# A change to a kernel

A Trainium2 kernel in raw Bass for eight cores. Each change is traced through the code before it is run; then its result is given, and at the end why.

## The inputs

From the reference program:

~~~python
kernel_name = 'mk_sandwich_d1_jaxref_1024_7ab660'
~~~

The reference program's inputs, by name, type and shape, before any split over the cores:

~~~text
L0_attn_x: float32 [8, 2048, 1024]
L0_attn_Wq: float32 [1024, 1024]
L0_attn_bq: float32 [1024]
L0_attn_Wk: float32 [1024, 1024]
L0_attn_bk: float32 [1024]
L0_attn_Wv: float32 [1024, 1024]
L0_attn_bv: float32 [1024]
L0_attn_Wo: float32 [1024, 1024]
L0_attn_bo: float32 [1024]
L0_ffn_ln1_g: float32 [1024]
L0_ffn_ln1_b: float32 [1024]
L0_ffn_ln2_g: float32 [1024]
L0_ffn_ln2_b: float32 [1024]
L0_ffn_Wq: float32 [1024, 1024]
L0_ffn_bq: float32 [1024]
L0_ffn_Wk: float32 [1024, 1024]
L0_ffn_bk: float32 [1024]
L0_ffn_Wv: float32 [1024, 1024]
L0_ffn_bv: float32 [1024]
L0_ffn_Wp: float32 [1024, 1024]
L0_ffn_bp: float32 [1024]
L0_ffn_gate_W: float32 [1024, 8]
L0_ffn_gate_b: float32 [8]
L0_ffn_exp_W1: float32 [8, 1024, 4096]
L0_ffn_exp_b1: float32 [8, 4096]
L0_ffn_exp_W2: float32 [8, 4096, 1024]
L0_ffn_exp_b2: float32 [8, 1024]
~~~

## The kernel

This version passes the check below. Parts that the changes do not touch are left out, as marked.

~~~python
import numpy as np
import ml_dtypes
from contextlib import ExitStack
import concourse.bass as bass
import concourse.mybir as mybir
from concourse.alu_op_type import AluOpType as OP
import concourse.bass_utils as bass_utils
F32 = mybir.dt.float32
BF16 = mybir.dt.bfloat16
I32 = mybir.dt.int32
AF = mybir.ActivationFunctionType
AX = mybir.AxisListType
D = 1024
T = 2048
NT = 16
NKC = 8
NPAIR = 8
NE = 8
LN_EPS = 1e-5
NEG = -1.0e9
UNIT0 = [0, 32, 96, 192]
N_UNIT = 320
CONV = [0, 1, 2, 3, 4, 5, 8, 9, 10, 11, 12, 13]
PACE = [10 * n // 3 for n in range(168)]
RING = 7
GROUPS = [("T", 0, 0, 0, 4), ("K", 0, 0, 0, 8), ("V", 0, 0, 0, 8), ("Q", 0, 0, 0, 8), ("T", 0, 1, 0, 4)]
# ... lines 27 to 42 left out
DONE = {}
# ... lines 44 to 46 left out
    DONE[_k, _a, _s] = _n
    DONE[_k, _a, _s, _i] = _n
N_GROUP = _n
BESIDE = {(0, 0): [("K", 0, 1), ("V", 0, 1), ("Q", 0, 1), ("T", 0, 2)],
# ... lines 51 to 57 left out
TAIL = [("O", 1, 3), ("T", 2, 2), ("L", 2, 2), ("T", 2, 3), ("L", 2, 3)]
COUNT = {"K": 8, "V": 8, "Q": 8, "O": 8, "T": 4, "B": 2, "L": 1}
STEPS = {"K": 8, "V": 8, "Q": 8, "O": 8, "T": 2, "B": 8, "L": 4}
H_SLOT = [[0, 1, 3, 4], [4, 2, 0, 1], [1, 1, 1, 1]]
Q_SLOT = [[2, 0, 1, 3], [3, 4, 2, 0]]
def share(a, qs, k):
    total = sum(COUNT[g[0]] * STEPS[g[0]] for g in BESIDE[a, qs])
    units = 8 * (4 * qs + 4) - 4
    return min(total, total * (k + 1) // units)
def context_step(i):
    return max(i + 2, 5 + i // 2)
NV = 39
TRASH = T
FAR = 1.0e6
def build_nc():
    nc = bass.Bass("TRN2", target_bir_lowering=False)
    def din(name, shape, dt=F32):
        return nc.dram_tensor(name, shape, dt, kind="ExternalInput").ap()
# ... lines 76 to 91 left out
    out_h = nc.dram_tensor("out", [T, D], F32, kind="ExternalOutput").ap()
    x1s_h = nc.dram_tensor("x1s", [T, D], F32, kind="Internal").ap()
    u_h = nc.dram_tensor("u_rows", [T + 128, D], F32, kind="Internal").ap()
    h2_h = nc.dram_tensor("h2_rows", [T + 128, D], BF16, kind="Internal").ap()
    web_h = nc.dram_tensor("web", [(NE - 1) * 6 * 128, 8192], BF16, kind="Internal").ap()
    wb_h = [nc.dram_tensor("wb%d" % i, [128, NKC * D], BF16, kind="Internal").ap() for i in range(5)]
    x_r = x_h.rearrange("(t p) d -> t p d", p=128)
    out_r = out_h.rearrange("(t p) d -> t p d", p=128)
    x1s_r = x1s_h.rearrange("(t p) d -> t p d", p=128)
    with ExitStack() as ctx:
        def sbt(name, shape, dt):
            return ctx.enter_context(nc.sbuf_tensor(name, shape, dt))
        def psb(name, shape, dt):
            return ctx.enter_context(nc.psum_tensor(name, shape, dt))
        def sem(name):
            return ctx.enter_context(nc.semaphore(name))
        identb = sbt("IDB", [128, 128], BF16)[:]
        MASK = sbt("MASK", [128, 128], BF16)
        PPB = sbt("PPB", [128, 80], F32)
        GWSB = sbt("GWSB", [128, 64], BF16)
        GB = sbt("GB", [128, 8], F32)
        LG = sbt("LG", [128, 128], F32)
        ST = sbt("ST", [128, 48], F32)
        XM = sbt("XM", [128, 16], F32)
        XR2 = sbt("XR2", [128, 32], F32)
        att_ctx = ExitStack()
        def sba(name, shape, dt):
            return att_ctx.enter_context(nc.sbuf_tensor(name, shape, dt))
        KT = sba("KT", [128, 16384], BF16)
        VT = sba("VT", [128, 16384], BF16)
        WS = [None, None, None]
        for i in (0, 2, 1):
            WS[i] = sba("WS%d" % i, [128, 8192], BF16)
        SL = [sba("SL%d" % i, [128, 4096], BF16) for i in range(5)]
        PR = [sba("PR%d" % i, [128, 1024], BF16) for i in range(RING)]
        Z = [sba("Z%d" % i, [128, 4096], BF16) for i in range(2)]
        ONE = sba("ONE", [128, 64], BF16)
        RB = sba("RB", [128, 512], F32)
        BOB = sba("BOB", [128, 1024], F32)
        X = [sba("X%d" % i, [128, 1024], F32) for i in range(2)]
        Y = [sba("Y%d" % i, [128, 1024], F32) for i in range(2)]
        att_ctx.close()
        exp_ctx = ExitStack()
        def sbx(name, shape, dt):
            return exp_ctx.enter_context(nc.sbuf_tensor(name, shape, dt))
        UPP = sbx("UPP", [128, 128], BF16)
        ONES = sbx("ONES", [128, 128], BF16)
        RC = sbx("RC", [128, 480], F32)
        B1A = sbx("B1A", [128, 256], F32)
        OH = sbx("OH", [128, 256], F32)
        RW = sbx("RW", [128, 512], F32)
        MB = sbx("MB", [128, 128], BF16)
        SLI = sbx("SLI", [128, 96], I32)
        WIX = sbx("WIX", [128, NV * 6], I32)
        WJX = sbx("WJX", [128, NV * 4], I32)
        BIX = sbx("BIX", [128, NV], I32)
        VOH = sbx("VOH", [128, NV * 8], F32)
        SB = sbx("SB", [128, 192], BF16)
        IOB = sbx("IOB", [128, 192], BF16)
        WF = sbx("WF", [128, 64], F32)
        META = sbx("META", [128, 2 * NV], I32)
# ... lines 153 to 156 left out
        W1C = [W1P[c // 2][:, (c % 2) * 4096:(c % 2) * 4096 + 4096] for c in range(6)] + [w[:] for w in W1S]
        W2C = [W2P[c // 2][:, (c % 2) * 4096:(c % 2) * 4096 + 4096] for c in range(6)] + [w[:] for w in W2S]
        MID = sbx("MID", [128, 2 * 4096], BF16)
        XG = [sbx("XG%d" % i, [128, 1024], BF16) for i in range(4)]
        XT = [sbx("XT%d" % i, [128, 1024], BF16) for i in range(2)]
        YS = [sbx("YS%d" % i, [128, 1024], F32) for i in range(2)]
# ... lines 163 to 168 left out
        cS = psb("cS", [128, 512], F32)
        fb = [psb("fb%d" % i, [128, 512], F32) for i in range(2)]
        banks = [sc[0][:, 0:512], sc[0][:, 512:1024], sc[1][:, 0:512], sc[1][:, 512:1024], cV[:], cS[:], fb[0][:], fb[1][:]]
        XL = [X[tt % 2][:] if tt < 12 else SL[3 + (tt - 12) // 2][:].bitcast(F32)[:, (tt % 2) * 1024:(tt % 2) * 1024 + 1024]
              for tt in range(NT)]
        FX = [W1C[tt // 2].bitcast(F32)[:, (tt % 2) * 1024:(tt % 2) * 1024 + 1024] for tt in range(NT)]
        FU = [W2C[tt // 2].bitcast(F32)[:, (tt % 2) * 1024:(tt % 2) * 1024 + 1024] for tt in range(NT)]
        banksb = [b.bitcast(BF16) for b in banks]
# ... lines 177 to 187 left out
        EPS = ST[:, 24:25]
# ... lines 189 to 197 left out
        METAF = META[:].bitcast(F32)
        AH = [YS[0][:].bitcast(BF16), YS[1][:].bitcast(BF16)]
        HT = B2B[:].bitcast(BF16)[:, 0:32 * NV]
        BV = MID[:, 0:5 * 32 * NV]
        d_const = sem("d_const")
        d_gw = sem("d_gw")
        d_x = [sem("d_x%d" % i) for i in range(4)]
        d_ws = [sem("d_ws%d" % i) for i in range(3)]
        d_wl = [sem("d_wl%d" % i) for i in range(3)]
        d_cw = [sem("d_cw%d" % i) for i in range(5)]
        d_bob = sem("d_bob")
        d_x1s = [sem("d_x1s0"), sem("d_x1s1")]
        d_route = sem("d_route")
        d_zero = sem("d_zero")
        d_cv = [sem("d_cv0"), sem("d_cv1")]
        d_ust = [sem("d_ust0"), sem("d_ust1")]
        d_xl = [sem("d_xl%d" % i) for i in range(4)]
        d_h2 = sem("d_h2")
        d_xg = [sem("d_xg%d" % i) for i in range(4)]
        d_w1 = [sem("d_w1_%d" % i) for i in range(8)]
        d_w2 = [sem("d_w2_%d" % i) for i in range(8)]
# ... lines 219 to 226 left out
        v_z = sem("v_z")
# ... lines 228 to 230 left out
        v_x1 = sem("v_x1")
        v_u = sem("v_u")
# ... lines 233 to 243 left out
        t_f = sem("t_f")
# ... lines 245 to 249 left out
        t_h = sem("t_h")
# ... lines 251 to 256 left out
        s_gelu = sem("s_gelu")
# ... lines 258 to 260 left out
        W_K, W_V, W_Q, W_O = [0, 1], [1, 2], [2, 0], [0, 1]
        XR = [X[0], X[1], Y[0], Y[1]]
        def sp(q):
            q.dma_start(out=identb, in_=identb_h).then_inc(d_const, 16)
            for tt in range(4):
                q.dma_start(out=XR[tt][:], in_=x_r[tt]).then_inc(d_x[tt], 16)
            q.dma_start(out=PPB[:], in_=pp_h).then_inc(d_const, 16)
            q.dma_start(out=MASK[:], in_=mask_h).then_inc(d_const, 16)
            q.dma_start(out=GB[:], in_=gb_h.partition_broadcast(128)).then_inc(d_const, 16)
            for tt in range(4, NT):
                q.wait_ge(v_z, tt - 3)
                q.dma_start(out=XR[tt % 4][:], in_=x_r[tt]).then_inc(d_x[tt % 4], 16)
            q.wait_ge(v_set, 1)
            for k in range(2):
                q.dma_start(out=u_h[TRASH:TRASH + 128, k * 512:(k + 1) * 512], in_=RB[:]).then_inc(d_zero, 16)
            q.dma_start(out=h2_h[TRASH:TRASH + 128, :], in_=RB[:].bitcast(BF16)).then_inc(d_zero, 16)
            q.dma_start(out=BOB[:], in_=abo_h.partition_broadcast(128)).then_inc(d_bob, 16)
            for sl in range(2):
                q.wait_ge(v_z, 13 + sl)
                q.dma_start(out=X[sl][:], in_=x_r[sl]).then_inc(d_x[sl], 16)
            q.wait_ge(d_cw[0], 16)
            q.wait_ge(t_f, DONE["K", 0, 3])
            q.dma_start(out=WS[0][:], in_=wb_h[0]).then_inc(d_wl[0], 16)
            q.wait_ge(d_cw[1], 16)
            q.wait_ge(t_f, DONE["V", 0, 3])
            q.dma_start(out=WS[1][:], in_=wb_h[1]).then_inc(d_wl[1], 16)
            q.wait_ge(d_cw[2], 16)
            q.wait_ge(t_f, DONE["Q", 0, 3])
            q.dma_start(out=WS[2][:], in_=wb_h[2]).then_inc(d_wl[2], 16)
            for tt in range(NT):
                sl = tt % 2
                if tt == 14:
                    q.wait_ge(d_cw[3], 16)
                    q.wait_ge(t_f, DONE["O", 0, 3, 3])
                    q.dma_start(out=WS[0][:], in_=wb_h[3]).then_inc(d_wl[0], 16)
                q.wait_ge(v_x1, tt + 1)
                q.dma_start(out=x1s_r[tt], in_=X[sl][:]).then_inc(d_x1s[sl], 16)
                if 1 <= tt < NT - 1:
                    q.wait_ge(v_z, 16 + tt)
                    q.wait_ge(d_x1s[1 - sl], 16 * ((tt - 1) // 2 + 1))
                    q.dma_start(out=X[1 - sl][:], in_=x_r[tt + 1]).then_inc(d_x[1 - sl], 16)
            q.wait_ge(v_f, DONE["O", 0, 3])
            q.dma_start(out=BOB[:], in_=fbp_h.partition_broadcast(128)).then_inc(d_bob, 16)
            for sl in range(2):
                q.wait_ge(v_z, 31 + sl)
                q.wait_ge(d_x1s[sl], 16 * 8)
                q.dma_start(out=X[sl][:], in_=x1s_r[sl]).then_inc(d_x[sl], 16)
            q.wait_ge(d_cw[4], 16)
            q.wait_ge(t_f, DONE["K", 1, 3])
            q.dma_start(out=WS[1][:], in_=wb_h[4]).then_inc(d_wl[1], 16)
            for tt in range(NT):
                sl = tt % 2
                if tt == 13:
                    q.wait_ge(t_c, 2 * N_UNIT)
                    q.dma_start(out=UPP[:], in_=upper_h).then_inc(d_route, 16)
                    q.dma_start(out=RC[:], in_=rc_h).then_inc(d_route, 16)
                    q.dma_start(out=B1A[:], in_=eb1_h).then_inc(d_route, 16)
                if tt == 8:
                    for k in range(4):
                        q.wait_ge(t_f, DONE["O", 1, k // 2])
                        q.dma_start(out=XL[12 + k], in_=x1s_r[12 + k]).then_inc(d_xl[k], 16)
                q.wait_ge(v_u, tt + 1)
                q.dma_start(out=u_h[tt * 128:(tt + 1) * 128, :], in_=XL[tt]).then_inc(d_ust[sl], 16)
                if 1 <= tt < 11:
                    q.wait_ge(v_z, 32 + tt)
                    q.wait_ge(d_ust[1 - sl], 16 * ((tt - 1) // 2 + 1))
                    q.dma_start(out=X[1 - sl][:], in_=x1s_r[tt + 1]).then_inc(d_x[1 - sl], 16)
                q.wait_ge(v_z, 33 + tt)
                q.dma_start(out=h2_h[tt * 128:(tt + 1) * 128, :],
                            in_=Z[(tt // 4) % 2][:, (tt % 4) * 1024:(tt % 4 + 1) * 1024]).then_inc(d_h2, 16)
            q.wait_ge(t_h, NV * 32)
            for tt in range(NT):
                q.dma_start(out=FX[tt], in_=x1s_r[tt]).then_inc(d_fx, 16)
            q.wait_ge(t_y, NV * 8)
            q.wait_ge(d_add, 16 * NV)
            for tt in range(NT):
                q.dma_start(out=FU[tt], in_=u_h[tt * 128:(tt + 1) * 128, :]).then_inc(d_fu[tt], 16)
            for tt in range(NT):
                q.wait_ge(v_out, tt + 1)
                q.dma_start(out=out_r[tt], in_=FX[tt]).then_inc(d_out, 16)
            q.wait_ge(d_out, 16 * NT)
        def pool(g):
            for tt in range(4):
                g.wait_ge(d_x[tt], 16)
            g.dma_start(out=wslot(0), in_=wsrc(aW["k"])).then_inc(d_ws[0], 16)
            g.dma_start(out=wslot(1), in_=wsrc(aW["v"])).then_inc(d_ws[1], 16)
# ... lines 347 to 371 left out
            def load_first(w_h, chunk, signal, c):
                for h in range(2):
                    g.dma_start(out=chunk[:, h * 2048:(h + 1) * 2048],
                                in_=w_h[c * 256:(c + 1) * 256, :].rearrange("(p h) x -> h p x", h=2)[h]).then_inc(signal, 16)
            def load_pair(v, j, pair, signal):
                at = v * 6 + j
                g.indirect_dma_start(out=pair[:], out_offset=None, in_=web_h,
                                     in_offset=bass.IndirectOffsetOnAxis(ap=WIX[:, at:at + 1], axis=0),
                                     bounds_check=last_row, oob_is_err=False).then_inc(signal, 16)
            def load_f32(v, w_h, c, chunk, signal):
                for h in range(2):
                    at = v * 4 + 2 * (c - 6) + h
                    g.indirect_dma_start(out=chunk[:, h * 2048:(h + 1) * 2048], out_offset=None, in_=w_h,
                                         in_offset=bass.IndirectOffsetOnAxis(ap=WJX[:, at:at + 1], axis=0),
                                         bounds_check=last_f32, oob_is_err=False).then_inc(signal, 16)
            def load_w1(v, c):
                if c == 0 and v <= 7:
                    for k in range(2):
                        g.wait_ge(d_cv[k], 16 * 12 * v)
                if c < 6:
                    g.wait_ge(t_h, (v - 1) * 32 + 4 * c + 8)
                    load_pair(v, c // 2, W1P[c // 2], d_w1[c])
                else:
                    g.wait_ge(t_h, (v - 1) * 32 + 4 * c + 4)
                    load_f32(v, w1_h, c, W1C[c], d_w1[c])
            def load_w2(v, c):
                if c < 6:
                    g.wait_ge(t_y, (v - 1) * 8 + c + 2)
                    load_pair(v, 3 + c // 2, W2P[c // 2], d_w2[c])
                else:
                    g.wait_ge(t_y, (v - 1) * 8 + c + 1)
                    load_f32(v, w2_h, c, W2C[c], d_w2[c])
            def load_b2(v):
                if v >= 1:
                    g.wait_ge(v_y, 2 * v)
                g.indirect_dma_start(out=B2B[:], out_offset=None, in_=eb2_h,
                                     in_offset=bass.IndirectOffsetOnAxis(ap=BIX[:, v:v + 1], axis=0),
                                     bounds_check=last_expert, oob_is_err=False).then_inc(d_b2, 16)
            def gather_x(v):
                if v >= 4:
                    g.wait_ge(t_xt, v - 3)
                g.indirect_dma_start(out=XG[v % 4][:], out_offset=None, in_=h2_h,
                                     in_offset=bass.IndirectOffsetOnAxis(ap=META[:, 2 * v:2 * v + 1], axis=0),
                                     bounds_check=last_token, oob_is_err=False).then_inc(d_xg[v % 4], 16)
            def add_out(v):
                g.wait_ge(v_ys, v + 1)
                if v >= 1:
                    g.wait_ge(d_add, 16 * v)
                g.indirect_dma_start(out=u_h, out_offset=bass.IndirectOffsetOnAxis(ap=META[:, 2 * v:2 * v + 1], axis=0),
                                     in_=YS[v % 2][:], in_offset=None, compute_op=OP.add).then_inc(d_add, 16)
            g.wait_ge(t_c, 2 * N_UNIT)
            g.wait_ge(t_f, DONE["Q", 1, 3])
            for c in range(8):
                if c >= 1:
                    at = c - 1
                    g.wait_ge(d_w1[at if at >= 6 else at // 2 * 2], 64 if at < 6 and at % 2 == 1 else 32)
                load_first(w1_h, W1C[c], d_w1[c if c >= 6 else c // 2 * 2], c)
            g.wait_ge(v_meta, 1)
            g.wait_ge(v_ix, 1)
            g.wait_ge(t_f, N_GROUP)
            g.wait_ge(v_f, N_GROUP)
            for sl in range(2):
                g.wait_ge(d_ust[sl], 16 * 8)
            g.wait_ge(d_h2, 16 * NT)
            g.wait_ge(d_zero, 48)
            for v in range(3):
                gather_x(v)
# ... lines 439 to 455 left out
        def pe(t):
            count = [0]
            def bank():
                g = count[0]
                if g >= 2:
                    t.wait_ge(v_f, g - 1)
                return g % 2
            def closed(i):
                count[0] += 1
                i.then_inc(t_f, 1)
# ... lines 466 to 510 left out
            def bias_row(a):
                t.wait_ge(d_wl[a], 16 * (a + 1))
                t.wait_ge(v_bv, a + 1)
                for ds in range(2):
                    b = bank()
                    for kc in range(NKC):
                        i = t.matmul(out=fb[b][:], lhsT=bvw[:, kc * 128:(kc + 1) * 128],
                                     rhs=WS[W_O[a]][:, kc * 1024 + ds * 512:kc * 1024 + ds * 512 + 512],
                                     start=(kc == 0), stop=(kc == 7))
                        if kc == 7:
                            closed(i)
                        yield
            def logits(s):
                t.wait_ge(d_gw, 16)
                t.wait_ge(v_f, DONE["T", 2, s])
                b = bank()
                for i4 in range(4):
                    for kc in range(NKC):
                        i = t.matmul(out=fb[b][:, i4 * 8:(i4 + 1) * 8],
                                     lhsT=SL[H_SLOT[2][s]][:, kc * 512 + i4 * 128:kc * 512 + i4 * 128 + 128],
                                     rhs=GWSB[:, kc * 8:(kc + 1) * 8], start=(kc == 0), stop=(kc == 7))
                    if i4 == 3:
                        closed(i)
                    yield
            def work(kind, a, s, first=0, n=None):
                if kind == "T":
                    return turn(a, s)
                if kind == "B":
                    return bias_row(a)
                if kind == "L":
                    return logits(s)
                return project(kind, a, s, first, COUNT[kind] if n is None else n)
# ... lines 543 to 623 left out
            def transpose_x(v):
                t.wait_ge(d_xg[v % 4], 16 * (v // 4 + 1))
                if v >= 1:
                    t.wait_ge(s_gelu, (v - 1) * 32 + 29)
                for kc in range(NKC):
                    i = t.transpose(out=banksb[0][:, kc * 128:(kc + 1) * 128], in_=XG[v % 4][:, kc * 128:(kc + 1) * 128],
                                    identity=identb)
                i.then_inc(t_xt, 1)
            def landed(signals, c, v):
                if c >= 6:
                    t.wait_ge(signals[c], 32 * (v + 1))
                elif c % 2 == 0:
                    t.wait_ge(signals[c], 16 * (v + 4))
            transpose_x(0)
            for v in range(NV):
                for hc in range(32):
                    c = hc // 4
                    if hc % 4 == 0:
                        landed(d_w1, c, v)
                    if hc == 0:
                        t.wait_ge(v_xt, v + 1)
                    if hc >= 4:
                        t.wait_ge(s_gelu, v * 32 + hc - 3)
                    elif hc >= 1 and v >= 1:
                        t.wait_ge(s_gelu, (v - 1) * 32 + 29 + hc)
                    for kc in range(NKC):
                        i = t.matmul(out=banks[hc % 4][:, 0:128], lhsT=W1C[c][:, kc * 512 + (hc % 4) * 128:kc * 512 + (hc % 4) * 128 + 128],
                                     rhs=XT[v % 2][:, kc * 128:(kc + 1) * 128], start=(kc == 0), stop=(kc == NKC - 1))
                    i.then_inc(t_h, 1)
                if v + 1 < NV:
                    transpose_x(v + 1)
# ... lines 655 to 658 left out
                for hc in range(32):
                    c = hc // 4
                    if hc % 4 == 0:
                        landed(d_w2, c, v)
                    t.wait_ge(s_gelu, v * 32 + hc + 1)
                    for ds in range(2):
                        i = t.matmul(out=banks[4 + (v % 2) * 2 + ds], lhsT=MID[:, (v % 2) * 4096 + hc * 128:(v % 2) * 4096 + hc * 128 + 128],
# ... lines 666 to 670 left out
        def dve(v):
# ... lines 672 to 675 left out
            def mine(i):
                own[0] += 1
                return i.then_inc(v_own, 1)
            def stats(src, half):
                if half == 0:
                    v.wait_ge(v_own, own[0])
                mine(v.bn_stats(out=bnsc[:, half * 6:half * 6 + 6], in_=src[:, half * 512:(half + 1) * 512]))
            def deviation(second=None):
# ... lines 684 to 689 left out
                else:
# ... lines 691 to 694 left out
                    v.tensor_scalar(out=vw[:, 1:2], in0=mv[n % 2][:, 1:2], scalar1=1.0 + LN_EPS, scalar2=LN_EPS * LN_EPS,
                                    op0=OP.mult, op1=OP.add).then_inc(v_var, 1)
                asked.append([here[0], here[0], second])
            def answered():
                n = len(asked)
                asked[n - 1][1] = here[0]
                v.wait_ge(v_var, n)
                v.wait_ge(s_rd, n)
                return mv[(n - 1) % 2][:, 0:1], rd[(n - 1) % 2]
            def normal(src, m, rr):
                n = tiles[0]
                slab = n // 4
                if slab >= 2 and n % 4 == 0:
                    a, s = (slab - 2) // 4, (slab - 2) % 4
                    v.wait_ge(t_f, DONE["T", a, s])
                    if slab >= 10:
                        v.wait_ge(d_h2, 16 * 4 * (slab - 9))
                v.wait_ge(v_own, own[0])
                v.tensor_scalar(out=Z[slab % 2][:, (n % 4) * 1024:(n % 4 + 1) * 1024], in0=src, scalar1=m, scalar2=rr,
                                op0=OP.subtract, op1=OP.mult).then_inc(v_z, 1)
                tiles[0] += 1
            def rows():
                for tt in range(NT):
                    x = XR[tt % 4]
                    v.wait_ge(d_x[tt % 4], 16 * (tt // 4 + 1))
                    stats(x, 0)
                    yield
# ... lines 722 to 727 left out
                    normal(x[:], *answered())
                    yield
                for tt in range(NT):
                    x, y = X[tt % 2], Y[tt % 2]
                    v.wait_ge(v_f, count[0])
                    stats(y, 0)
                    yield
# ... lines 735 to 740 left out
                    m, r = answered()
                    mine(v.tensor_scalar(out=y[:], in0=y[:], scalar1=m, scalar2=r, op0=OP.subtract, op1=OP.mult))
                    yield
                    v.wait_ge(d_x[tt % 2], 16 * (4 + tt // 2 + 1))
                    v.wait_ge(v_own, own[0])
                    v.tensor_tensor(out=x[:], in0=y[:], in1=x[:], op=OP.add).then_inc(v_x1, 1)
                    tiles[2] += 1
                    yield
                    v.wait_ge(v_x1, tt + 1)
                    stats(x, 0)
                    yield
# ... lines 752 to 755 left out
                    yield
                    yield
                    answered()
                    normal(x[:], XM[:, tt:tt + 1], XR2[:, 2 * tt + 1:2 * tt + 2])
                    v.wait_ge(v_z, tiles[0])
                    mine(v.scalar_tensor_tensor(out=XM[:, tt:tt + 1], in0=XM[:, tt:tt + 1], scalar=-1.0,
                                                in1=XR2[:, 2 * tt:2 * tt + 1], op0=OP.mult, op1=OP.mult))
                    yield
                for tt in range(NT):
                    x, y = XL[tt], Y[tt % 2]
                    if tt < 12:
                        v.wait_ge(d_x[tt % 2], 16 * (12 + tt // 2 + 1))
                    else:
                        v.wait_ge(d_xl[tt - 12], 16)
                    v.wait_ge(v_f, count[0])
                    v.scalar_tensor_tensor(out=x[:], in0=x[:], scalar=XR2[:, 2 * tt:2 * tt + 1], in1=y[:],
                                           op0=OP.mult, op1=OP.add).then_inc(v_u, 1)
                    tiles[2] += 1
                    yield
                    v.wait_ge(v_u, tt + 1)
                    stats(x, 0)
                    yield
# ... lines 778 to 780 left out
                    yield
                    yield
                    yield
                    normal(x[:], *answered())
                    yield
            norms = rows()
            at = [0, 0]
            def advance(k):
                for _ in range(k):
                    tt = at[0]
                    if tt >= 48 or (tt >= 16 and at[1] == 0 and tiles[1] <= tt - 16):
                        return
                    next(norms)
                    at[1] += 1
                    if at[1] == (6 if tt < 16 else 13 if tt < 32 else 7):
                        at[0], at[1] = tt + 1, 0
            def need_normal(n):
                while tiles[0] < n:
                    before = tuple(at)
                    advance(1)
                    assert tuple(at) != before
            def need_rows(n):
                while tiles[2] < n:
                    before = tuple(at)
                    advance(1)
                    assert tuple(at) != before
            def evict(kind, a, s, first, n):
                hs, qsl = SL[H_SLOT[min(a, 2)][s]], SL[Q_SLOT[min(a, 1)][s]]
                if kind == "T":
                    need_normal(16 * a + 4 * s + 4)
                if kind == "B":
                    mine(v.tensor_copy(out=bvw.rearrange("p (c j) -> p c j", j=128),
                                       in_=bv[a].unsqueeze(2).broadcast_to([128, 8, 128])))
                    v.wait_ge(v_own, own[0])
                    v.tensor_copy(out=spare, in_=bv[a][:, 0:1]).then_inc(v_bv, 1)
                for c in range(first, first + n):
# ... lines 817 to 820 left out
                    if kind == "O":
                        tile = a * 16 + 4 * s + c // 2
                        if c % 2 == 0:
                            need_rows(tile - 1)
                            if 2 <= tile < 18:
                                v.wait_ge(v_x1, tile - 1)
                            if tile >= 18:
                                v.wait_ge(v_u, tile - 17)
                        y = Y[tile % 2][:, (c % 2) * 512:(c % 2) * 512 + 512]
                        bo = BOB[:, (c % 2) * 512:(c % 2) * 512 + 512]
# ... lines 831 to 865 left out
            def work(kind, a, s, first=0, n=None):
                return evict(kind, a, s, first, COUNT[kind] if n is None else n)
            def divide(a, qs, p):
                pair = a * 32 + qs * 8 + p
                v.wait_ge(s_rs, pair + 1)
                v.tensor_tensor(out=SL[Q_SLOT[a][qs]][:, p * 512:(p + 1) * 512], in0=cV[:], in1=RB[:], op=OP.mult).then_inc(v_c, 1)
# ... lines 872 to 911 left out
            def cube(x):
                return x.rearrange("p (t e) -> p t e", e=8)
# ... lines 914 to 924 left out
            def choose(logits, top, hot):
                mine(v.reduce_max(out=top, in_=logits, axis=AX.X))
                v.wait_ge(v_own, own[0])
                mine(v.tensor_tensor(out=wk, in0=logits, in1=over(top), op=OP.is_equal))
                v.wait_ge(v_own, own[0])
                mine(v.scalar_tensor_tensor(out=wk, in0=wk, scalar=-16.0, in1=each(iota8), op0=OP.mult, op1=OP.add))
                v.wait_ge(v_own, own[0])
                mine(v.tensor_reduce(out=km, in_=wk, axis=AX.X, op=OP.min))
                v.wait_ge(v_own, own[0])
                mine(v.tensor_tensor(out=hot, in0=wk, in1=over(km), op=OP.is_equal))
                v.wait_ge(v_own, own[0])
# ... lines 936 to 974 left out
            mine(v.tensor_scalar(out=SLI[:, 64:96], in0=SLI[:, 0:32], scalar1=7, scalar2=None, op0=OP.logical_shift_right))
            v.wait_ge(v_own, own[0])
            mine(v.tensor_copy(out=SB[:, 0:64], in_=SLI[:, 32:96]))
            for sl in range(2):
                v.wait_ge(d_ust[sl], 16 * 8)
            v.wait_ge(d_h2, 16 * NT)
            v.wait_ge(v_own, own[0])
            for k in range(2):
                mine(v.tensor_tensor(out=AH[k].rearrange("p (j q) -> p j q", q=128),
# ... lines 984 to 1045 left out
            def first_bias(n):
                b1t = B1T[:].rearrange("p (h e) -> p h e", e=8)
                if n >= 1:
                    v.wait_ge(v_b1, n)
                mine(v.tensor_tensor(out=b1t, in0=B1A[:].rearrange("p (h e) -> p h e", e=8),
                                     in1=VOH[:, n * 8:(n + 1) * 8].unsqueeze(1).broadcast_to([128, 32, 8]), op=OP.mult))
                v.wait_ge(v_own, own[0])
                if n >= 2:
                    v.wait_ge(s_gelu, (n - 1) * 32)
                v.reduce_sum(out=B1V[n % 2][:], in_=b1t, axis=AX.X).then_inc(v_b1, 1)
            def tokens(n):
                v.wait_ge(t_xt, n + 1)
                if n >= 2:
                    v.wait_ge(t_h, (n - 1) * 32)
                for kc in range(NKC):
                    i = v.tensor_scalar(out=XT[n % 2][:, kc * 128:(kc + 1) * 128], in0=banksb[0][:, kc * 128:(kc + 1) * 128],
                                        scalar1=ln_g[1][:, kc:kc + 1], scalar2=ln_b[1][:, kc:kc + 1], op0=OP.mult, op1=OP.add)
                i.then_inc(v_xt, 1)
# ... lines 1064 to 1096 left out
        def act(s):
            own = [0]
            def mine(i):
                own[0] += 1
                return i.then_inc(s_own, 1)
# ... lines 1102 to 1120 left out
            def invert(a, qs, p):
                pair = a * 32 + qs * 8 + p
                s.wait_ge(t_c, a * N_UNIT + UNIT0[qs] + (p + 1) * (4 * qs + 4))
                if pair >= 1:
                    s.wait_ge(v_c, pair)
                else:
                    s.wait_ge(d_zero, 48)
                mine(s.activation(out=RB[:], in_=cS[:], func=AF.Ln))
                s.wait_ge(s_own, own[0])
                s.activation(out=RB[:], in_=RB[:], func=AF.Exp, scale=-1.0).then_inc(s_rs, 1)
            s.wait_ge(v_set, 3)
            answer(-1)
            for a in range(2):
                late = []
                for qs in range(4):
                    nkt = 4 * qs + 4
                    for p in range(NPAIR):
                        for kt in range(nkt):
# ... lines 1139 to 1143 left out
                            s.activation(out=PR[u % RING][:].rearrange("p (h c) -> p h c", h=2)[:, :, j * 128:512],
                                         in_=sc[u % 2][:].rearrange("p (h c) -> p h c", h=2)[:, :, j * 128:512],
                                         func=AF.Exp).then_inc(s_exp, 1)
                            if kt == nkt - 1:
                                late.append((UNIT0[qs] + p * nkt + context_step(kt), qs, p))
# ... lines 1149 to 1158 left out
            s.wait_ge(s_own, own[0])
            s.activation(out=RW[:, 336:352], in_=RW[:, 496:512], func=AF.Exp, scale=-1.0).then_inc(s_gate, 1)
            for n in range(NV):
                s.wait_ge(v_b1, n + 1)
                for hc in range(32):
                    s.wait_ge(t_h, n * 32 + hc + 1)
                    if n >= 2 and hc == 0:
                        s.wait_ge(t_y, (n - 1) * 8)
                    s.activation(out=MID[:, (n % 2) * 4096 + hc * 128:(n % 2) * 4096 + hc * 128 + 128], in_=banks[hc % 4][:, 0:128], func=AF.Gelu,
                                 bias=B1V[n % 2][:, hc:hc + 1]).then_inc(s_gelu, 1)
            s.wait_ge(d_fx, 16 * NT)
            for tt in range(NT):
                s.wait_ge(v_fin, tt + 1)
# ... lines 1172 to 1176 left out
                s.wait_ge(s_own, own[0])
                s.activation(out=FX[tt], in_=FX[tt], func=AF.Identity, bias=RW[:, 96 + tt:97 + tt]).then_inc(s_fin, 1)
        block = ctx.enter_context(nc.Block())
        @block.tensor
        def _(eng):
            pe(eng)
        @block.vector
        def _(eng):
            dve(eng)
        @block.scalar
        def _(eng):
            act(eng)
        @block.gpsimd
        def _(eng):
            pool(eng)
        @block.sync
        def _(eng):
            sp(eng)
    return nc
_NC_CACHE = None
def kernel(**inputs):
    global _NC_CACHE
    if _NC_CACHE is None:
        _NC_CACHE = build_nc()
# ... lines 1201 to 1245 left out
~~~

## The check

Each version is built for the chip and then run in the instruction-level simulator with its race detector on. The run must end, and the outputs must be finite and agree with the reference within bounds. A version can fail by a data race, a semaphore race, a deadlock, NaN or inf, wrong values, a read of memory that it has not written, or a refusal by the build. The simulator fills memory that was never written with NaN and refuses most reads of bytes that still belong to an earlier tile.

## Change 1, to the kernel above

~~~diff
--- before.py
+++ after.py
@@ -60,6 +60,10 @@
 STEPS = {"K": 8, "V": 8, "Q": 8, "O": 8, "T": 2, "B": 8, "L": 4}
 H_SLOT = [[0, 1, 3, 4], [4, 2, 0, 1], [1, 1, 1, 1]]
 Q_SLOT = [[2, 0, 1, 3], [3, 4, 2, 0]]
+ROOM = [["X0", "X1", "W0", "W1", "W2", "W3", "X0", "X1", "W0", "W1", "X0", "X1", "S0", "S1", "S2", "S3"],
+        ["X0", "X1", "V0", "V1", "V2", "V3", "W0", "W1", "W2", "W3", "X0", "X1", "S0", "S1", "S2", "S3"]]
+def turns(a, tt):
+    return sum(r == ROOM[a][tt] for r in ([] if a == 0 else ROOM[0]) + ROOM[a][:tt + 1])
 def share(a, qs, k):
     total = sum(COUNT[g[0]] * STEPS[g[0]] for g in BESIDE[a, qs])
     units = 8 * (4 * qs + 4) - 4
@@ -169,8 +173,14 @@
         cS = psb("cS", [128, 512], F32)
         fb = [psb("fb%d" % i, [128, 512], F32) for i in range(2)]
         banks = [sc[0][:, 0:512], sc[0][:, 512:1024], sc[1][:, 0:512], sc[1][:, 512:1024], cV[:], cS[:], fb[0][:], fb[1][:]]
-        XL = [X[tt % 2][:] if tt < 12 else SL[3 + (tt - 12) // 2][:].bitcast(F32)[:, (tt % 2) * 1024:(tt % 2) * 1024 + 1024]
-              for tt in range(NT)]
+        part = lambda w, i: w[:].bitcast(F32)[:, i * 1024:(i + 1) * 1024]
+        room = [{"X0": X[0][:], "X1": X[1][:]}, {"X0": X[0][:], "X1": X[1][:]}]
+        for k in range(4):
+            for a in range(2):
+                room[a]["W%d" % k] = part(WS[2], k)
+                room[a]["V%d" % k] = part(WS[0], k)
+                room[a]["S%d" % k] = part(SL[3 * a + k // 2], k % 2)
+        XA = [[room[a][r] for r in ROOM[a]] for a in range(2)]
         FX = [W1C[tt // 2].bitcast(F32)[:, (tt % 2) * 1024:(tt % 2) * 1024 + 1024] for tt in range(NT)]
         FU = [W2C[tt // 2].bitcast(F32)[:, (tt % 2) * 1024:(tt % 2) * 1024 + 1024] for tt in range(NT)]
         banksb = [b.bitcast(BF16) for b in banks]
@@ -206,13 +216,13 @@
         d_wl = [sem("d_wl%d" % i) for i in range(3)]
         d_cw = [sem("d_cw%d" % i) for i in range(5)]
         d_bob = sem("d_bob")
-        d_x1s = [sem("d_x1s0"), sem("d_x1s1")]
+        rooms = ["X0", "X1"] + [r + str(k) for r in "VWS" for k in range(4)]
+        d_in = {r: sem("d_in" + r) for r in rooms}
+        d_back = {r: sem("d_back" + r) for r in rooms}
         d_route = sem("d_route")
         d_zero = sem("d_zero")
         d_cv = [sem("d_cv0"), sem("d_cv1")]
-        d_ust = [sem("d_ust0"), sem("d_ust1")]
-        d_xl = [sem("d_xl%d" % i) for i in range(4)]
-        d_h2 = sem("d_h2")
+        d_h2 = [sem("d_h2_%d" % i) for i in range(4)]
         d_xg = [sem("d_xg%d" % i) for i in range(4)]
         d_w1 = [sem("d_w1_%d" % i) for i in range(8)]
         d_w2 = [sem("d_w2_%d" % i) for i in range(8)]
@@ -275,59 +285,80 @@
                 q.dma_start(out=u_h[TRASH:TRASH + 128, k * 512:(k + 1) * 512], in_=RB[:]).then_inc(d_zero, 16)
             q.dma_start(out=h2_h[TRASH:TRASH + 128, :], in_=RB[:].bitcast(BF16)).then_inc(d_zero, 16)
             q.dma_start(out=BOB[:], in_=abo_h.partition_broadcast(128)).then_inc(d_bob, 16)
-            for sl in range(2):
-                q.wait_ge(v_z, 13 + sl)
-                q.dma_start(out=X[sl][:], in_=x_r[sl]).then_inc(d_x[sl], 16)
+            def bring(a, tt):
+                r = ROOM[a][tt]
+                n = turns(a, tt)
+                if n >= 2:
+                    q.wait_ge(d_back[r], 16 * (n - 1))
+                q.dma_start(out=XA[a][tt], in_=(x_r if a == 0 else x1s_r)[tt]).then_inc(d_in[r], 16)
+            for tt in range(2):
+                q.wait_ge(v_z, 13 + tt)
+                bring(0, tt)
             q.wait_ge(d_cw[0], 16)
             q.wait_ge(t_f, DONE["K", 0, 3])
             q.dma_start(out=WS[0][:], in_=wb_h[0]).then_inc(d_wl[0], 16)
+            q.wait_ge(t_f, DONE["Q", 0, 3])
+            for tt in range(2, 6):
+                bring(0, tt)
             q.wait_ge(d_cw[1], 16)
             q.wait_ge(t_f, DONE["V", 0, 3])
             q.dma_start(out=WS[1][:], in_=wb_h[1]).then_inc(d_wl[1], 16)
-            q.wait_ge(d_cw[2], 16)
-            q.wait_ge(t_f, DONE["Q", 0, 3])
-            q.dma_start(out=WS[2][:], in_=wb_h[2]).then_inc(d_wl[2], 16)
             for tt in range(NT):
-                sl = tt % 2
                 if tt == 14:
                     q.wait_ge(d_cw[3], 16)
                     q.wait_ge(t_f, DONE["O", 0, 3, 3])
                     q.dma_start(out=WS[0][:], in_=wb_h[3]).then_inc(d_wl[0], 16)
                 q.wait_ge(v_x1, tt + 1)
-                q.dma_start(out=x1s_r[tt], in_=X[sl][:]).then_inc(d_x1s[sl], 16)
-                if 1 <= tt < NT - 1:
-                    q.wait_ge(v_z, 16 + tt)
-                    q.wait_ge(d_x1s[1 - sl], 16 * ((tt - 1) // 2 + 1))
-                    q.dma_start(out=X[1 - sl][:], in_=x_r[tt + 1]).then_inc(d_x[1 - sl], 16)
+                q.dma_start(out=x1s_r[tt], in_=XA[0][tt]).then_inc(d_back[ROOM[0][tt]], 16)
+                if tt in (3, 4, 5, 6):
+                    q.wait_ge(v_z, 16 + tt - 2)
+                    bring(0, tt + 3)
+                if tt in (8, 9):
+                    q.wait_ge(v_z, 16 + tt - 1)
+                    bring(0, tt + 2)
+                    q.wait_ge(t_f, DONE["O", 0, 1])
+                    bring(0, tt + 4)
+                if tt == 11:
+                    q.wait_ge(v_z, 16 + 10)
+                    for k in range(4):
+                        q.wait_ge(d_back["W%d" % k], 32 if k < 2 else 16)
+                    q.wait_ge(d_cw[2], 16)
+                    q.dma_start(out=WS[2][:], in_=wb_h[2]).then_inc(d_wl[2], 16)
+                    q.wait_ge(t_f, DONE["O", 0, 2])
+                    bring(0, 14)
+                    bring(0, 15)
             q.wait_ge(v_f, DONE["O", 0, 3])
             q.dma_start(out=BOB[:], in_=fbp_h.partition_broadcast(128)).then_inc(d_bob, 16)
-            for sl in range(2):
-                q.wait_ge(v_z, 31 + sl)
-                q.wait_ge(d_x1s[sl], 16 * 8)
-                q.dma_start(out=X[sl][:], in_=x1s_r[sl]).then_inc(d_x[sl], 16)
+            for tt in range(NT):
+                q.wait_ge(d_back[ROOM[0][tt]], 16 * turns(0, tt))
+            q.wait_ge(v_z, 32)
+            for tt in range(2):
+                bring(1, tt)
             q.wait_ge(d_cw[4], 16)
             q.wait_ge(t_f, DONE["K", 1, 3])
             q.dma_start(out=WS[1][:], in_=wb_h[4]).then_inc(d_wl[1], 16)
+            q.wait_ge(t_f, DONE["V", 1, 3])
+            q.wait_ge(t_f, DONE["Q", 1, 3])
+            for tt in range(2, 10):
+                bring(1, tt)
             for tt in range(NT):
-                sl = tt % 2
                 if tt == 13:
                     q.wait_ge(t_c, 2 * N_UNIT)
                     q.dma_start(out=UPP[:], in_=upper_h).then_inc(d_route, 16)
                     q.dma_start(out=RC[:], in_=rc_h).then_inc(d_route, 16)
                     q.dma_start(out=B1A[:], in_=eb1_h).then_inc(d_route, 16)
+                q.wait_ge(v_u, tt + 1)
+                q.dma_start(out=u_h[tt * 128:(tt + 1) * 128, :], in_=XA[1][tt]).then_inc(d_back[ROOM[1][tt]], 16)
+                if tt in (3, 4):
+                    q.wait_ge(v_z, 33 + tt - 3)
+                    bring(1, tt + 7)
                 if tt == 8:
                     for k in range(4):
                         q.wait_ge(t_f, DONE["O", 1, k // 2])
-                        q.dma_start(out=XL[12 + k], in_=x1s_r[12 + k]).then_inc(d_xl[k], 16)
-                q.wait_ge(v_u, tt + 1)
-                q.dma_start(out=u_h[tt * 128:(tt + 1) * 128, :], in_=XL[tt]).then_inc(d_ust[sl], 16)
-                if 1 <= tt < 11:
-                    q.wait_ge(v_z, 32 + tt)
-                    q.wait_ge(d_ust[1 - sl], 16 * ((tt - 1) // 2 + 1))
-                    q.dma_start(out=X[1 - sl][:], in_=x1s_r[tt + 1]).then_inc(d_x[1 - sl], 16)
+                        bring(1, 12 + k)
                 q.wait_ge(v_z, 33 + tt)
                 q.dma_start(out=h2_h[tt * 128:(tt + 1) * 128, :],
-                            in_=Z[(tt // 4) % 2][:, (tt % 4) * 1024:(tt % 4 + 1) * 1024]).then_inc(d_h2, 16)
+                            in_=Z[(tt // 4) % 2][:, (tt % 4) * 1024:(tt % 4 + 1) * 1024]).then_inc(d_h2[tt // 4], 16)
             q.wait_ge(t_h, NV * 32)
             for tt in range(NT):
                 q.dma_start(out=FX[tt], in_=x1s_r[tt]).then_inc(d_fx, 16)
@@ -421,6 +452,9 @@
                                      in_=YS[v % 2][:], in_offset=None, compute_op=OP.add).then_inc(d_add, 16)
             g.wait_ge(t_c, 2 * N_UNIT)
             g.wait_ge(t_f, DONE["Q", 1, 3])
+            for k in range(4):
+                g.wait_ge(d_back["V%d" % k], 16)
+                g.wait_ge(d_back["W%d" % k], 48 if k < 2 else 32)
             for c in range(8):
                 if c >= 1:
                     at = c - 1
@@ -430,9 +464,10 @@
             g.wait_ge(v_ix, 1)
             g.wait_ge(t_f, N_GROUP)
             g.wait_ge(v_f, N_GROUP)
-            for sl in range(2):
-                g.wait_ge(d_ust[sl], 16 * 8)
-            g.wait_ge(d_h2, 16 * NT)
+            for tt in range(NT):
+                g.wait_ge(d_back[ROOM[1][tt]], 16 * turns(1, tt))
+            for k in range(4):
+                g.wait_ge(d_h2[k], 64)
             g.wait_ge(d_zero, 48)
             for v in range(3):
                 gather_x(v)
@@ -624,7 +659,7 @@
             def transpose_x(v):
                 t.wait_ge(d_xg[v % 4], 16 * (v // 4 + 1))
                 if v >= 1:
-                    t.wait_ge(s_gelu, (v - 1) * 32 + 29)
+                    t.wait_ge(s_gelu, (v - 1) * 32 + 20)
                 for kc in range(NKC):
                     i = t.transpose(out=banksb[0][:, kc * 128:(kc + 1) * 128], in_=XG[v % 4][:, kc * 128:(kc + 1) * 128],
                                     identity=identb)
@@ -642,12 +677,12 @@
                         landed(d_w1, c, v)
                     if hc == 0:
                         t.wait_ge(v_xt, v + 1)
-                    if hc >= 4:
-                        t.wait_ge(s_gelu, v * 32 + hc - 3)
-                    elif hc >= 1 and v >= 1:
-                        t.wait_ge(s_gelu, (v - 1) * 32 + 29 + hc)
+                    if hc % 4 == 0 and hc >= 16:
+                        t.wait_ge(s_gelu, v * 32 + hc - 12)
+                    elif hc % 4 == 0 and v >= 1:
+                        t.wait_ge(s_gelu, (v - 1) * 32 + hc + 20)
                     for kc in range(NKC):
-                        i = t.matmul(out=banks[hc % 4][:, 0:128], lhsT=W1C[c][:, kc * 512 + (hc % 4) * 128:kc * 512 + (hc % 4) * 128 + 128],
+                        i = t.matmul(out=banks[c % 4][:, (hc % 4) * 128:(hc % 4) * 128 + 128], lhsT=W1C[c][:, kc * 512 + (hc % 4) * 128:kc * 512 + (hc % 4) * 128 + 128],
                                      rhs=XT[v % 2][:, kc * 128:(kc + 1) * 128], start=(kc == 0), stop=(kc == NKC - 1))
                     i.then_inc(t_h, 1)
                 if v + 1 < NV:
@@ -708,7 +743,7 @@
                     a, s = (slab - 2) // 4, (slab - 2) % 4
                     v.wait_ge(t_f, DONE["T", a, s])
                     if slab >= 10:
-                        v.wait_ge(d_h2, 16 * 4 * (slab - 9))
+                        v.wait_ge(d_h2[slab - 10], 64)
                 v.wait_ge(v_own, own[0])
                 v.tensor_scalar(out=Z[slab % 2][:, (n % 4) * 1024:(n % 4 + 1) * 1024], in0=src, scalar1=m, scalar2=rr,
                                 op0=OP.subtract, op1=OP.mult).then_inc(v_z, 1)
@@ -728,7 +763,7 @@
                     normal(x[:], *answered())
                     yield
                 for tt in range(NT):
-                    x, y = X[tt % 2], Y[tt % 2]
+                    x, y = XA[0][tt], Y[tt % 2]
                     v.wait_ge(v_f, count[0])
                     stats(y, 0)
                     yield
@@ -741,9 +776,9 @@
                     m, r = answered()
                     mine(v.tensor_scalar(out=y[:], in0=y[:], scalar1=m, scalar2=r, op0=OP.subtract, op1=OP.mult))
                     yield
-                    v.wait_ge(d_x[tt % 2], 16 * (4 + tt // 2 + 1))
+                    v.wait_ge(d_in[ROOM[0][tt]], 16 * turns(0, tt))
                     v.wait_ge(v_own, own[0])
-                    v.tensor_tensor(out=x[:], in0=y[:], in1=x[:], op=OP.add).then_inc(v_x1, 1)
+                    v.tensor_tensor(out=x, in0=y[:], in1=x, op=OP.add).then_inc(v_x1, 1)
                     tiles[2] += 1
                     yield
                     v.wait_ge(v_x1, tt + 1)
@@ -756,19 +791,16 @@
                     yield
                     yield
                     answered()
-                    normal(x[:], XM[:, tt:tt + 1], XR2[:, 2 * tt + 1:2 * tt + 2])
+                    normal(x, XM[:, tt:tt + 1], XR2[:, 2 * tt + 1:2 * tt + 2])
                     v.wait_ge(v_z, tiles[0])
                     mine(v.scalar_tensor_tensor(out=XM[:, tt:tt + 1], in0=XM[:, tt:tt + 1], scalar=-1.0,
                                                 in1=XR2[:, 2 * tt:2 * tt + 1], op0=OP.mult, op1=OP.mult))
                     yield
                 for tt in range(NT):
-                    x, y = XL[tt], Y[tt % 2]
-                    if tt < 12:
-                        v.wait_ge(d_x[tt % 2], 16 * (12 + tt // 2 + 1))
-                    else:
-                        v.wait_ge(d_xl[tt - 12], 16)
+                    x, y = XA[1][tt], Y[tt % 2]
+                    v.wait_ge(d_in[ROOM[1][tt]], 16 * turns(1, tt))
                     v.wait_ge(v_f, count[0])
-                    v.scalar_tensor_tensor(out=x[:], in0=x[:], scalar=XR2[:, 2 * tt:2 * tt + 1], in1=y[:],
+                    v.scalar_tensor_tensor(out=x, in0=x, scalar=XR2[:, 2 * tt:2 * tt + 1], in1=y[:],
                                            op0=OP.mult, op1=OP.add).then_inc(v_u, 1)
                     tiles[2] += 1
                     yield
@@ -781,7 +813,7 @@
                     yield
                     yield
                     yield
-                    normal(x[:], *answered())
+                    normal(x, *answered())
                     yield
             norms = rows()
             at = [0, 0]
@@ -808,6 +840,10 @@
                 hs, qsl = SL[H_SLOT[min(a, 2)][s]], SL[Q_SLOT[min(a, 1)][s]]
                 if kind == "T":
                     need_normal(16 * a + 4 * s + 4)
+                if kind == "T" and a == 1 and s >= 2:
+                    need_normal(26 + 2 * s)
+                    for k in range(2):
+                        v.wait_ge(d_back[ROOM[0][8 + 2 * s + k]], 16 * turns(0, 8 + 2 * s + k))
                 if kind == "B":
                     mine(v.tensor_copy(out=bvw.rearrange("p (c j) -> p c j", j=128),
                                        in_=bv[a].unsqueeze(2).broadcast_to([128, 8, 128])))
@@ -975,9 +1011,10 @@
             mine(v.tensor_scalar(out=SLI[:, 64:96], in0=SLI[:, 0:32], scalar1=7, scalar2=None, op0=OP.logical_shift_right))
             v.wait_ge(v_own, own[0])
             mine(v.tensor_copy(out=SB[:, 0:64], in_=SLI[:, 32:96]))
-            for sl in range(2):
-                v.wait_ge(d_ust[sl], 16 * 8)
-            v.wait_ge(d_h2, 16 * NT)
+            for tt in range(NT):
+                v.wait_ge(d_back[ROOM[1][tt]], 16 * turns(1, tt))
+            for k in range(4):
+                v.wait_ge(d_h2[k], 64)
             v.wait_ge(v_own, own[0])
             for k in range(2):
                 mine(v.tensor_tensor(out=AH[k].rearrange("p (j q) -> p j q", q=128),
@@ -1161,10 +1198,10 @@
             for n in range(NV):
                 s.wait_ge(v_b1, n + 1)
                 for hc in range(32):
-                    s.wait_ge(t_h, n * 32 + hc + 1)
+                    s.wait_ge(t_h, n * 32 + hc // 4 * 4 + 4)
                     if n >= 2 and hc == 0:
                         s.wait_ge(t_y, (n - 1) * 8)
-                    s.activation(out=MID[:, (n % 2) * 4096 + hc * 128:(n % 2) * 4096 + hc * 128 + 128], in_=banks[hc % 4][:, 0:128], func=AF.Gelu,
+                    s.activation(out=MID[:, (n % 2) * 4096 + hc * 128:(n % 2) * 4096 + hc * 128 + 128], in_=banks[hc // 4 % 4][:, (hc % 4) * 128:(hc % 4) * 128 + 128], func=AF.Gelu,
                                  bias=B1V[n % 2][:, hc:hc + 1]).then_inc(s_gelu, 1)
             s.wait_ge(d_fx, 16 * NT)
             for tt in range(NT):
~~~

### Trace

1. Hunks in order.
- `ROOM`, `turns`: host tables naming the buffer of each residual tile.
- `XA` replaces `XL`: tiles live in X0/X1, quarters of WS[2] (W) and WS[0] (V), and halves of SL (S).
- Semaphores: 14 `d_in`, 14 `d_back`, four `d_h2`; `d_x1s`, `d_ust`, `d_xl` go.
- `sp`: `bring`, a later WS[2] load, new store and load order.
- `pool`: waits on V and W rooms before the W1 loads; final waits per tile.
- `pe`: layer-1 matmuls use `banks[c % 4]`, four column blocks per bank; new `s_gelu` thresholds.
- `dve`: per-room waits, T guard, `d_h2` list.
- `act`: waits per group of four; reads the new columns.

2. Expert banks. Chunk c covers hc 4c to 4c+3 in bank c % 4, so bank 0 serves c=0 and c=4. At hc=16 the wait is `v * 32 + 4`, which is the GELU of hc 0..3, the previous users. At hc=28 it is v*32+16, covering c=3. For the next tile, hc=0 waits (v-1)*32+20 (hc 16..19), hc=4 waits 24, hc=8 waits 28, hc=12 waits 32. Every bank is drained first.

3. Does ACT read a bank that PE is still writing? ACT waits `n * 32 + hc // 4 * 4 + 4`: the whole group is done, and PE's next group goes to another bank. The Trainium skill's PSUM page makes two engines in one bank × quadrant an error even at disjoint columns; the group wait answers that. `start=True` clears bits across the bank, but each of the four groups closes before the next opens, and cleared bits leave the data. Accumulation stays right.

4. The transpose fills bank 0 (8×128 bf16 is 2 KiB). `transpose_x(v+1)` waits v*32+20, the last GELU on bank 0. The next hc=0 waits `v_xt`, after DVE's read. For v=0, hc=1..15 carry no `s_gelu` wait, but the `v_xt` wait at hc=0 precedes them on PE, and DVE's earlier bank reads lie before `tokens(0)`. Hang: hc=16 needs four GELUs, which need t_h 4, already issued. That closes.

5. Room counts. X0 holds tiles 0, 6, 10 (turns 1, 2, 3), then 0, 10 of the second pass (4, 5). W0 holds 2, 8, then 6 (1, 2, 3). W2 holds 4, then 8 (1, 2). V rooms have one turn; S rooms two. Pool's `48 if k < 2 else 32` and V's 16 match, as do SP's 32 and 16 before the WS[2] load. Each room has one DMA in flight per semaphore: `bring` waits the previous store. Parts are 1024 fp32, four to a WS and two to an SL, in bounds.

6. First-pass brings. Tiles 0 and 1 wait v_z 13 and 14, when X[0] and X[1] lose tiles 12 and 13. Tiles 2..5 wait DONE Q,0,3, the last reader of WS[2]. At tt=3, v_z 17 frees X0 for tile 6; at tt=6, v_z 20 frees W1 for tile 9. At tt=8, v_z 23 frees X0 (tile 6) for tile 10; at tt=9, v_z 24 for tile 11. Normals are covered by v_z and stores by `d_back`.

7. SL rooms. Tiles 12, 13 sit in SL[0], `Q_SLOT[0][1]`, read last by O(0,1); the wait is on DONE O,0,1. Tiles 14, 15 sit in SL[1], after O(0,2). Later writers are T(1,2) into SL[0] and T(1,3) into SL[1]; `evict` calls need_normal(30) or (32) and waits the stores. Second-pass SL[3], SL[4] wait O(1,0), O(1,1). No overlap.

8. Could need_normal(30) trip its `assert`? T(1,2) must follow the eviction of O(0,3) tiles 12 and 13. The order stands in lines left out. TAIL places O(1,3) before T(2,2), the same shape one layer later. It cannot be settled from the printed lines.

9. WS[2] reload. V of layer 1 reads WS[2]. The load waits v_x1 12, v_z 26 (tiles 0..9 normalised) and all four W stores, so the bytes are safe. Could PE reach V(1,0) before DVE has produced x1 of tile 11? Then DVE would sit on V's `t_f` and hang. If V(1,0) follows O(0,3), `need_rows(tile - 1)` at tile 15 forces 14 x1 tiles, more than 12, and the load is free to go. Q(1,0) already had to follow O(0,3) through WS[0] at tt=14. V's place is left out, so this stays an open risk.

10. Early waits on SP. Tile 2 formerly came after the Q,0,3 wait that preceded the loop, so that dependency existed before and adds no cycle. In the second pass tiles 2..9 now wait V(1,3) and Q(1,3), where formerly K(1,3) alone of the three stood in front. A hang needs O(1,0) rows past tile 1 to be demanded of DVE before Q(1,3); again the order is not printed.

11. Second-pass data. Before `bring(1, 0)` SP waits every x1s store at its final turn and v_z 32, so the DRAM reads are ordered. WS[0] (Q) and WS[2] (V) are past their last readers. Tile 10 at tt=3 waits v_z 33 (tile 0 normalised) and d_back X0 at 64; tile 11 waits 34.

12. Pool's W1 loads overwrite attention memory. Stores on V and W rooms are waited, but DVE also reads those rooms for `stats` and `normal` after v_u. The tile 9 store is issued after SP's `v_z` wait of 33+8=41, so the W3 wait implies tiles 0..8 are normalised. Only tile 9, in the last quarter of WS[2], lacks a v_z order. Do the W1 chunks reach it? KT and VT take 64 KiB, WS[0] runs to 80, WS[2] to 96, W3 from 92. Printed tensors before line 153 add to about 11.5 KiB, and the W1 chunks need 64 KiB. Placed directly after, they end near 76 KiB, inside WS[0], well short of 92. Lines 153 to 156 are left out, so the placement is not proved. Tiles 2..5, which would be touched, are ordered.

13. Remaining hunks. `d_h2[slab - 10]` at 64 is the four stores of the slab last in that Z buffer; pool and DVE wait all four lists at 64. `x` is now an AP, which `stats` slices. Net semaphore growth is 23 on roughly a hundred, under the 256 on the core, of which some are reserved. First-pass `d_x` tops out at 64, matching its remaining waiters.

14. Weighing. Bank rotation, room counts and store waits close on printed lines. The riskiest new access is the late WS[2] load; its bytes are guarded by `q.wait_ge(d_back["W%d" % k], 32 if k < 2 else 16)` with v_z 26. What remains is a hang or build assertion if the hidden schedule puts V(1,0) or T(1,2) too early, and a race on W3 if a W1 chunk reaches it. None is shown by the printed lines, so the forecast is a pass, with a hang the likeliest alternative.

Verdict before the run: it passes the check (chance of passing: 69 in 100).

### Result

The version passed the check. It also gave the right result on a Trainium2 chip.

## Why change 1 passed

A near version failed with a semaphore race:

~~~text
SemaphoreRace: DVE (I-25229) waits for semaphore $150 d_h2 >= 64, which can be met by SP (I-33800) (incremented it to 16), SP (I-33804) (incremented it to 32), SP (I-33808) (incremented it to 48), SP (I-33815) (incremented it to 64) and also by SP (I-33800) (incremented it to 16), SP (I-33826) (incremented it to 96), SP (I-33830) (incremented it to 112), SP (I-33834) (incremented it to 128): on hardware the wait may pass after either.
~~~

From that version to this one:

~~~diff
--- before.py
+++ after.py
@@ -223,5 +223,5 @@
         d_zero = sem("d_zero")
         d_cv = [sem("d_cv0"), sem("d_cv1")]
-        d_h2 = sem("d_h2")
+        d_h2 = [sem("d_h2_%d" % i) for i in range(4)]
         d_xg = [sem("d_xg%d" % i) for i in range(4)]
         d_w1 = [sem("d_w1_%d" % i) for i in range(8)]
@@ -359,5 +359,5 @@
                 q.wait_ge(v_z, 33 + tt)
                 q.dma_start(out=h2_h[tt * 128:(tt + 1) * 128, :],
-                            in_=Z[(tt // 4) % 2][:, (tt % 4) * 1024:(tt % 4 + 1) * 1024]).then_inc(d_h2, 16)
+                            in_=Z[(tt // 4) % 2][:, (tt % 4) * 1024:(tt % 4 + 1) * 1024]).then_inc(d_h2[tt // 4], 16)
             q.wait_ge(t_h, NV * 32)
             for tt in range(NT):
@@ -467,5 +467,6 @@
             for tt in range(NT):
                 g.wait_ge(d_back[ROOM[1][tt]], 16 * turns(1, tt))
-            g.wait_ge(d_h2, 16 * NT)
+            for k in range(4):
+                g.wait_ge(d_h2[k], 64)
             g.wait_ge(d_zero, 48)
             for v in range(3):
@@ -743,5 +744,5 @@
                     v.wait_ge(t_f, DONE["T", a, s])
                     if slab >= 10:
-                        v.wait_ge(d_h2, 16 * 4 * (slab - 9))
+                        v.wait_ge(d_h2[slab - 10], 64)
                 v.wait_ge(v_own, own[0])
                 v.tensor_scalar(out=Z[slab % 2][:, (n % 4) * 1024:(n % 4 + 1) * 1024], in0=src, scalar1=m, scalar2=rr,
@@ -1013,5 +1014,6 @@
             for tt in range(NT):
                 v.wait_ge(d_back[ROOM[1][tt]], 16 * turns(1, tt))
-            v.wait_ge(d_h2, 16 * NT)
+            for k in range(4):
+                v.wait_ge(d_h2[k], 64)
             v.wait_ge(v_own, own[0])
             for k in range(2):
@@ -1197,5 +1199,5 @@
                 s.wait_ge(v_b1, n + 1)
                 for hc in range(32):
-                    s.wait_ge(t_h, n * 32 + hc + 1)
+                    s.wait_ge(t_h, n * 32 + hc // 4 * 4 + 4)
                     if n >= 2 and hc == 0:
                         s.wait_ge(t_y, (n - 1) * 8)
~~~

The easiest place to break was the reuse of the Z buffers. Slab 10 (second-pass tiles 8 to 11) rewrites `Z[0]`, so DVE must know that the `h2` stores of tiles 0 to 3 have landed. The passing line is `v.wait_ge(d_h2[slab - 10], 64)`: semaphore 0 receives only those four increments of 16, through `d_h2[tt // 4]`, so 64 has one meaning.

The near version counted all 16 stores on one `d_h2`. The last hunk of the diff, ACT's `t_h` wait, has no part in this message. Its message says that `>= 64` can be met by the increments to 16, 32, 48 and 64, or by 16, 96, 112 and 128. By the issue order those are tiles 0 to 3, or tile 0 with tiles 5 to 7. The rule, in the message and on the Trainium skill's DMA page, is that later DMAs can fill the count before an earlier one has landed.

The original kernel had that shared wait too. There, tile 8's load likely protected it: SP first waited `d_ust[0]` at 64, which includes tile 6's `u` store, issued after the `h2` stores of tiles 0 to 5. The DMA page makes an increment land after earlier writes of the same engine. Now tile 8 sits in `W2`, loaded before the store loop, and that chain is gone.

The trace in hindsight. The forecast was right. Step 13 came nearest to the deciding risk: it matched the four stores to the Z buffer, but did not ask whether later stores could meet the wait, nor see that removing the `d_ust` waits likely made the split necessary. Step 14 named the WS[2] load as riskiest instead.

Step 12's "about 11.5 KiB" is false: the printed tensors total 11,468 bytes, 11.2 KiB, so directly placed W1 chunks would end near 75.2 KiB. V3 starts at 76 KiB and is then not reached, so step 12's "Tiles 2..5, which would be touched" is also false: they would be tiles 2 to 4. The conclusion is unchanged.

Steps 8, 9 and 10 rested on left-out order and step 12 on left-out placement. The pass settles those doubts for this build: no hang, no assertion and no reported race.

To carry over. When tile loads are moved earlier and waits on other stores are removed, check every remaining intermediate wait on a semaphore shared by several DMAs in flight: list which later increments could fill its count, and where one of them is ordered neither after the wait nor after the increments that the wait counts, and no chain of waits already tells the waiter that the counted ones have landed, add such an order or give each group that is waited for separately its own semaphore.
